# A change to a kernel

A Trainium2 kernel in raw Bass. Each change is traced through the code before it is run; then its result is given, and at the end why.

## The inputs

The reference program's inputs, by name, type and shape:

~~~text
L0_attn_x: float32 [1, 1024, 256]
L0_attn_Wq: float32 [256, 256]
L0_attn_Wk: float32 [64, 256]
L0_attn_Wv: float32 [64, 256]
L0_attn_Wo: float32 [256, 256]
L0_ffn_w_gate: float32 [256, 8]
L0_ffn_w1: float32 [8, 256, 512]
L0_ffn_w3: float32 [8, 256, 512]
L0_ffn_w2: float32 [8, 512, 256]
L1_attn_in_proj_w: float32 [10272, 256]
L1_attn_conv_w: float32 [6144, 1, 4]
L1_attn_conv_b: float32 [6144]
L1_attn_dt_bias: float32 [32]
L1_attn_A_log: float32 [32]
L1_attn_D: float32 [32]
L1_attn_norm_w: float32 [4096]
L1_attn_out_proj_w: float32 [256, 4096]
L1_ffn_w_gate: float32 [256, 1024]
L1_ffn_w_up: float32 [256, 1024]
L1_ffn_w_down: float32 [1024, 256]
~~~

## The kernel

This version passes the check below. Parts that the changes do not touch are left out, as marked.

~~~python
from contextlib import ExitStack
import concourse.bass as bass
from concourse import mybir
F32 = mybir.dt.float32
F32R = mybir.dt.float32r
BF16 = mybir.dt.bfloat16
U32 = mybir.dt.uint32
I32 = mybir.dt.int32
ALU = mybir.AluOpType
ACT = mybir.ActivationFunctionType
AX_X = mybir.AxisListType.X
P = 128
D = 256
S = 1024
TT = S // P
KD = D // P
BANK = 512
LN_EPS = 1e-5
class Space:
    def __init__(self, nc, ctx, prefix):
        self.nc, self.ctx, self.prefix, self.sems = nc, ctx, prefix, []
    def sb(self, name, shape, dt=F32):
        return self.ctx.enter_context(self.nc.sbuf_tensor(f"{self.prefix}_{name}", shape, dt))
    def ps(self, name, shape, dt=F32):
        return self.ctx.enter_context(self.nc.psum_tensor(f"{self.prefix}_{name}", shape, dt))
    def sem(self, name):
        self.sems.append(self.ctx.enter_context(self.nc.semaphore(f"{self.prefix}_{name}")))
        return self.sems[-1]
# ... lines 29 to 47 left out
        last = nc.vector.bn_stats(stats[:, t, :], x[:, t, :])
    return last
class LayerNorm:
    def __init__(self, sp, stats, banks, keep_f32=True, parts=None):
        self.banks = banks
        self.stats = stats
# ... lines 54 to 56 left out
        self.eps = sp.sb("ln_eps", [P, 1])
# ... lines 58 to 68 left out
    PAIRS = TT // 2
# ... lines 70 to 76 left out
        for half in range(2):
# ... lines 78 to 92 left out
        for half in range(2):
# ... lines 94 to 118 left out
EXPERTS = 8
# ... lines 120 to 128 left out
def moe_layer(nc, xres, stats, ident, route, w_gate, w1, w3, w2, rows, sums, pool_dma, tag):
    with ExitStack() as ctx:
        sp = Space(nc, ctx, tag)
# ... lines 132 to 134 left out
        eps = sp.sb("eps", [P, 1])
# ... lines 136 to 151 left out
        more = sp.sb("more_than", [P, EXPERTS, EXPERTS])
        count = sp.sb("items_of", [P, EXPERTS])
        upto = sp.sb("items_up_to", [P, EXPERTS])
        before = sp.sb("items_before", [P, EXPERTS])
# ... lines 156 to 179 left out
        out_ps = [sp.ps(f"out{b}", [P, BANK]) for b in range(2)]
# ... lines 181 to 234 left out
        def _(dve):
            step = 0
            def then(ins):
                nonlocal step
                step += 1
                ins.then_inc(q["router"], 1)
                dve.wait_ge(q["router"], step)
# ... lines 242 to 289 left out
            then(nc.vector.tensor_tensor_scan(upto[:], route["ones"][:, 0:EXPERTS], count[:], 0.0, ALU.mult, ALU.add))
# ... lines 291 to 329 left out
            def weigh(i):
                b = i % 2
                dve.wait_ge(q["out_done"], i + 1)
                if i == 0:
                    dve.wait_ge(q["slot_w_done"], 1)
                if i >= 2:
                    dve.wait_ge(summed, 16 * (i - 1))
                nc.vector.tensor_scalar(y[b][:], out_ps[b][:, 0:D], slot_w[:, i:i + 1], None, ALU.mult).then_inc(q["y_done"], 1)
# ... lines 338 to 498 left out
def attention_layer(nc, xres, stats, ident, cos_t, sin_t, w_qkv, w_o, tag):
    with ExitStack() as ctx:
        sp = Space(nc, ctx, tag)
# ... lines 502 to 529 left out
        turn_ps = sp.ps("turn", [P, 4, P])
# ... lines 531 to 534 left out
        wh, wl = sp.sem("w_hi_done"), sp.sem("w_lo_done")
# ... lines 536 to 546 left out
        fin = sp.sem("added")
# ... lines 548 to 953 left out
def sparse_ffn_layer(nc, xres, stats, ident, w_gate, w_up, w_down, tag, is_last=False):
    with ExitStack() as ctx:
        sp = Space(nc, ctx, tag)
# ... lines 957 to 959 left out
        eps = sp.sb("eps", [P, 1])
# ... lines 961 to 984 left out
        out_ps = sp.ps("out", [P, D])
        w_parts = (("gate", 0), ("up", 0), ("gate", 1), ("up", 1), ("down", 0))
        loaded = {(n, c): sp.sem(f"{n}{c}_loaded") for n, c in w_parts}
        w_hi_done = sp.sem("w_hi_done")
        w_lo_done = {n: sp.sem(f"w_{n}_lo_done") for n in w_names}
        eps_done, mv_done, std_done, rstd_done = (sp.sem(n) for n in ("eps_done", "mv_done", "std_done", "rstd_done"))
        xn_done, x_turned, x_hi_done, x_lo_done = (sp.sem(n) for n in ("xn_done", "x_turned", "x_hi_done", "x_lo_done"))
        gate_done, up_done, silu_done, h_done = (sp.sem(n) for n in ("gate_done", "up_done", "silu_done", "h_done"))
        mag_done, sparse, steps = sp.sem("mag_done"), sp.sem("sparse"), sp.sem("sparsify_steps")
        h_turned, hT_hi_done, hT_lo_done = (sp.sem(n) for n in ("h_turned", "hT_hi_done", "hT_lo_done"))
        out_done, added = sp.sem("out_done"), sp.sem("added")
# ... lines 996 to 1024 left out
        def _(dve):
# ... lines 1026 to 1071 left out
            def add(t):
# ... lines 1073 to 1154 left out
        def _(pe):
            def turn_x(t, b):
# ... lines 1157 to 1161 left out
                last.then_inc(x_turned, 1)
            def ups(t, b, c, between=lambda: None):
# ... lines 1164 to 1167 left out
                for n, bank, done in (("gate", gate_ps[c], gate_done), ("up", up_ps[c], up_done)):
                    if static(t) and t == 0:
                        pe.wait_ge(w_lo_done[n], c + 1)
# ... lines 1171 to 1186 left out
            def down(t):
                pe.wait_ge(hT_lo_done, 2 * t + 2)
                if static(t) and t == 0:
                    pe.wait_ge(w_lo_done["down"], 1)
                else:
                    pe.wait_ge(added, t)
# ... lines 1193 to 1208 left out
HM = 32
PD = 128
NS_ = 128
G = 8
IN = HM * PD
# ... lines 1214 to 1216 left out
NORM_HEADS = IN // G // PD
NC = S // P
NORM_EPS = 1e-6
MASKED = -1e30
def conv_scalar(nc, out, ps, w, bias):
    return nc.scalar.activation(out, ps, ACT.Identity, bias=bias, scale=w(TAPS - 1))
# ... lines 1223 to 1228 stand in the diff
        keep = dict(
            xhi=sp.sb("xnT_hi", [P, KD, S], F32R), xlo=sp.sb("xnT_lo", [P, KD, S], F32R),
            cT=sp.sb("cT", [P, G, S]),
            b_tok=sp.sb("b_tok", [P, G, NC - 1, NS_]),
# ... lines 1233 to 1248 stand in the diff
        dt, ncum, w_conv, b_conv = keep["dt"], keep["ncum"], keep["w_conv"], keep["b_conv"]
        wdt = sp.sb("w_dt", [P, KD, HM])
        wdt_hi = sp.sb("w_dt_hi", [P, KD, HM], F32R)
        wdt_lo = sp.sb("w_dt_lo", [P, KD, HM], F32R)
# ... lines 1253 to 1265 stand in the diff
        pre = [sp.sb(f"conv{n}", [P, S]) for n in range(2)]
        bT = [sp.sb(f"bT{b}", [P, S]) for b in range(2)]
        proj_ps = [sp.ps(f"proj{n}", [P, S]) for n in range(2)]
        turn_ps = [sp.ps(f"turn{n}", [P, 4, P]) for n in range(2)]
        cb_ps = [sp.ps(f"cb{n}", [P, 4, P]) for n in range(2)]
        ln = LayerNorm(sp, stats, [turn_ps_flat(t) for t in turn_ps + cb_ps], keep_f32=False, parts=(keep["xhi"], keep["xlo"]))
        small_in, wdt_in, wdt_split = sp.sem("small_in"), sp.sem("w_dt_in"), sp.sem("w_dt_split")
        w_in = [sp.sem(f"w_in{b}") for b in range(2)]
        w_hi_done, w_lo_done = sp.sem("w_hi_done"), sp.sem("w_lo_done")
# ... lines 1275 to 1280 stand in the diff
        ctx.callback(sp.clear_sems)
        block = ctx.enter_context(nc.Block())
        def edge(g):
            return (isinstance(g, int) and g == 0), (isinstance(g, int) and g == G - 1)
# ... lines 1285 to 1294 left out
        def _(sync):
            sync.dma_start(wdt[:], in_w[:, DT0:DT0 + HM].rearrange("(k p) n -> p k n", p=P)).then_inc(wdt_in, 16)
# ... lines 1297 to 1299 left out
            for dst, src in small:
                sync.dma_start(dst, src).then_inc(small_in, 16)
# ... lines 1302 to 1305 left out
            load(0, 0)
            load(1, 1)
            load_head(sync, in_w, keep["w_raw"], 0, head_in)
            with sync.Fori(0, G // 2 - 1) as i:
# ... lines 1310 to 1330 stand in the diff
            heads = [P, NC, HM]
            n = 0
            def then(ins):
                nonlocal n
                n += 1
                ins.then_inc(step, 1)
                dve.wait_ge(step, n)
            def step_sizes():
# ... lines 1339 to 1344 left out
                then(nc.vector.scalar_tensor_tensor(dt[:], z[:], 0.0, z2[:], ALU.max, ALU.add))
                then(nc.vector.scalar_tensor_tensor(adt[:], dt[:], -1.0, a[:].unsqueeze(1).broadcast_to(heads), ALU.mult, ALU.mult))
            def decays():
                dve.wait_ge(cum_mm, 1)
# ... lines 1349 to 1360 stand in the diff
                tile = HM + G * n + g
                for k in (2, 1, 0):
                    dve.wait_ge(first_tap, 2 * g + n + 1) if k == 2 else dve.wait_ge(tapped, 6 * g + 3 * n + 2 - k)
                    conv_tap(nc, pre[n][:], proj_ps[n][:], w(tile), k).then_inc(tapped, 1)
            def body(g, b):
                taps(g, 0)
                if is_group(g, 1):
                    decays()
                taps(g, 1)
# ... lines 1370 to 1376 stand in the diff
            nc.scalar.copy(wdt_hi[:], wdt[:]).then_inc(wdt_split, 1)
            def high(g, b):
                act.wait_ge(w_in[b], 32 * (g // 2 + 1) if isinstance(g, int) else 16 * (g - b) + 32)
                if not isinstance(g, int) or g >= 2:
                    act.wait_ge(projected, 2 * (g - 1))
                nc.scalar.copy(w_hi[b][:], w_raw[b][:]).then_inc(w_hi_done, 1)
            ln.scalar(nc, before_copies=lambda: high(0, 0))
            act.wait_ge(small_in, 7 * 16)
            def step_sizes():
                act.wait_ge(step, 2)
                nc.scalar.activation(z2[:], z2[:], ACT.Exp).then_inc(act_step, 1)
                act.wait_ge(consts, 1)
                act.wait_ge(act_step, 1)
                nc.scalar.activation(a[:], alog[:], ACT.Exp)
                nc.scalar.activation(z2[:], z2[:], ACT.Ln, bias=ones[:, 0:1]).then_inc(act_step, 1)
            def decays():
                act.wait_ge(step, 6)
                nc.scalar.activation(keep["to_end"][:], z2[:], ACT.Exp)
# ... lines 1395 to 1402 stand in the diff
                if not edge(g)[0]:
                    act.wait_ge(silu_done, 2 * g - 1 + n)
                conv_scalar(nc, pre[n][:].unsqueeze(1), proj_ps[n][:].unsqueeze(1), lambda k: w_conv[:, bass.ds(tile, 1), k],
                            b_conv[:, bass.ds(tile, 1)]).then_inc(first_tap, 1)
            def silu(g, b, n):
                act.wait_ge(tapped, 6 * g + 3 * n + 3)
# ... lines 1409 to 1414 left out
                nc.scalar.activation(out, pre[n][:].unsqueeze(1), ACT.Silu).then_inc(silu_done, 1)
            def copy_b(g):
                for half in range(2):
                    act.wait_ge(b_turned, 2 * g + half + 1)
                    c = 4 - half
                    nc.scalar.copy(b_tok[:, bass.ds(g, 1), 4 * half:4 * half + c, :],
                                   turn_ps[half][:, 0:c, :].unsqueeze(1)).then_inc(b_copied, 1)
            def copy_cb(g):
                for half in range(2):
                    act.wait_ge(cb_mm, 2 * g + half + 1)
                    nc.scalar.copy(cb[:, bass.ds(g, 1), 4 * half:4 * half + 4, :], cb_ps[half][:].unsqueeze(1)).then_inc(cb_copied, 1)
# ... lines 1426 to 1445 left out
            nc.scalar.copy(keep["w_hi"][0][:], keep["w_raw"][:]).then_inc(head_split, 1)
# ... lines 1447 to 1449 left out
        def _(pe):
            ln.tensor(nc, ident)
            def project(g, b, n):
                pe.wait_ge(w_lo_done, g + 1)
                pe.wait_ge(tapped, 6 * g - 3 + 3 * n) if not edge(g)[0] else None
# ... lines 1455 to 1462 left out
            def turn_b(g, b):
                pe.wait_ge(silu_done, 2 * g + 1)
                if is_group(g, 1):
                    pe.wait_ge(cumT_done, 2)
# ... lines 1467 to 1473 left out
            def products(g, b):
                pe.wait_ge(silu_done, 2 * g + 2)
                if not edge(g)[0]:
                    pe.wait_ge(cb_copied, 2 * g)
# ... lines 1478 to 1491 left out
            def running_sums():
                pe.wait_ge(consts, 1)
                pe.wait_ge(step, 4)
                flat = cb_ps[1][:].rearrange("p c n -> p (c n)")
                rhs = adt[:].rearrange("p c h -> p (c h)")
# ... lines 1497 to 1507 stand in the diff
                project(g, b, 0)
                if is_group(g, 1):
                    running_sums()
                if not first:
# ... lines 1512 to 1521 left out
            products(G - 1, 1)
def load_head(sync, in_w, w_raw, n, loaded):
    for m, col in enumerate((X0, 0)):
        src = in_w[:, bass.ds(col + n * PD, PD)].rearrange("(k p) n -> p k n", p=P)
# ... lines 1526 to 1544 stand in the diff
        states = sp.sb("states", [P, NC - 1, PD])
        v = sp.sb("v", [P, NORM_HEADS + 2, S])
        squares = sp.sb("squares", [P, S])
        ones = sp.sb("ones", [P, 2])
        eps = sp.sb("eps", [P, 1])
# ... lines 1550 to 1574 stand in the diff
        PAIRS = TT // 2
        OUT_PAIRS = ((0, None), (1, 2), (3, None), (None, None))
        SUMS = NORM_HEADS - 1
        def is_at(n, k):
            return isinstance(n, int) and n == k
        def after(n, k):
            return not isinstance(n, int) or n >= k
        def v_row(j):
            jn = j % NORM_HEADS
            return jn + 2 if jn >= 2 else 2 * (j // NORM_HEADS) + jn
        def heads(eng, body):
            for n in range(G):
                body(n, n, n // NORM_HEADS)
            with eng.Fori(1, HM // G - 1) as i:
                for j in range(G):
                    body(i * G + j, j, i * (G // NORM_HEADS) + j // NORM_HEADS)
            for n in range(HM - G, HM):
# ... lines 1592 to 1598 stand in the diff
                load_head(sync, in_w, w_raw, n, w_in[b])
            def load_out(gw):
                if after(gw, 1):
                    sync.wait_ge(q["out_mm"], PAIRS * gw)
                src = out_w[bass.ds(gw * NORM_HEADS * PD, NORM_HEADS * PD), :].rearrange("(j p) d -> p j d", p=P)
                sync.dma_start(w_out[:], src).then_inc(w_out_in, 16)
# ... lines 1605 to 1615 stand in the diff
        @block.gpsimd
# ... lines 1617 to 1635 stand in the diff
            def xend_of(n):
                if after(n, 1):
                    pool.wait_ge(q["state_mm"], n)
                for half in range(2):
                    cs = slice(4 * half, min(4 * half + 4, NC - 1))
                    pool.wait_ge(q["xdt_done"], 2 * n + half + 1)
                    nc.gpsimd.tensor_tensor(xend[:, cs, :], xdt[:, cs, :], to_end[:, cs, bass.ds(n, 1)]
                                            .broadcast_to([P, cs.stop - cs.start, PD]), ALU.mult).then_inc(q["xend_done"], 1)
            def sum_squares(n, j, gw):
                jn = j % NORM_HEADS
                if jn:
                    pool.wait_ge(q["squared"], n + 1)
                    pool.wait_ge(q["summed"], SUMS * gw + jn - 1)
                    nc.gpsimd.tensor_tensor(squares[:], squares[:], gs[j % 2][:], ALU.add).then_inc(q["summed"], 1)
            def scale_out(gw):
                pool.wait_ge(w_out_in, 16 * (gw + 1))
                nc.gpsimd.tensor_tensor(w_out[:], w_out[:], norm_w[:, bass.ds(gw * NORM_HEADS, NORM_HEADS)]
                                        .unsqueeze(2).broadcast_to([P, NORM_HEADS, D]), ALU.mult).then_inc(q["w_out_scaled"], 1)
# ... lines 1654 to 1660 stand in the diff
                    cgrow_of(n + 1, (j + 1) % G)
# ... lines 1662 to 1671 stand in the diff
            def w(n):
                return lambda k: w_conv[:, bass.ds(n, 1), k]
            def tap(n, j, k):
                if k == 2:
                    dve.wait_ge(q["first_tap"], n + 1)
                else:
                    dve.wait_ge(q["tapped"], 3 * n + 2 - k)
                conv_tap(nc, xs[j % 2][:], proj_ps[:], w(n), k).then_inc(q["tapped"], 1)
            def scale_x(n):
                for half in range(2):
                    dve.wait_ge(q["x_turned"], 2 * n + half + 1)
                    if after(n, 1):
                        dve.wait_ge(q["state_mm"], n)
                        dve.wait_ge(q["xend_done"], 2 * n)
                    nc.vector.tensor_tensor(xdt[:, 4 * half:4 * half + 4, :], turn_ps[half][:],
                                            dt[:, 4 * half:4 * half + 4, bass.ds(n, 1)].broadcast_to([P, 4, PD]),
                                            ALU.mult).then_inc(q["xdt_done"], 1)
# ... lines 1689 to 1695 stand in the diff
                    dve.wait_ge(q["state_mm"], n + 1)
                    if after(n, 1):
                        dve.wait_ge(q["y_mm"], n)
                    nc.vector.tensor_copy(states[:, 0, :], new).then_inc(q["state_done"], 1)
                else:
                    dve.wait_ge(q["state_done"], (NC - 1) * n + c)
# ... lines 1702 to 1712 stand in the diff
                    dve.wait_ge(q["out_mm"], PAIRS * gw)
                nc.vector.tensor_tensor(v[:, v_row(j), :], xs[b][:], gs[b][:], ALU.mult).then_inc(q["v_done"], 1)
            def copy_sums(gw):
                dve.wait_ge(q["norm_mm"], gw + 1)
                if after(gw, 1):
                    dve.wait_ge(q["std_done"], gw)
                nc.vector.tensor_copy(sums[:], turn_ps[1][:, 3, 0:TT]).then_inc(q["sums_done"], 1)
            def norm(gw):
# ... lines 1721 to 1729 stand in the diff
                    last = nc.vector.scalar_tensor_tensor(xres[:, t, :], out[:, m, :], rnorm[:, t:t + 1],
                                                          xres[:, t, :], ALU.mult, ALU.add)
                last.then_inc(q["added"], 1)
            def body(n, j, gw):
# ... lines 1734 to 1756 stand in the diff
            for k in (2, 1, 0):
                tap(0, 0, k)
            scale_x(0)
            for half in range(2):
# ... lines 1761 to 1764 left out
            for p in range(PAIRS):
                add_out(G - 1, p, tail_ps[p])
                dve.wait_ge(q["added"], PAIRS * (G - 1) + p + 1)
                token_stats(nc, stats, xres, (2 * p, 2 * p + 1))
        @block.scalar
        def _(act):
            def high(n, b):
                act.wait_ge(w_in[b], 32 * ((n + 1) // 2) if isinstance(n, int) else 16 * (n + b))
                if after(n, 2):
                    act.wait_ge(q["gate_projected"], n - 1)
                nc.scalar.copy(w_hi[b][:], w_raw[:]).then_inc(q["w_hi_done"], 1)
            def tap(n, j):
                act.wait_ge(q["x_projected"], n + 1)
                if after(n, 2):
                    act.wait_ge(q["v_done"], n - 1)
                conv_scalar(nc, xs[j % 2][:].unsqueeze(1), proj_ps[:].unsqueeze(1), lambda k: w_conv[:, bass.ds(n, 1), k],
                            b_conv[:, bass.ds(n, 1)]).then_inc(q["first_tap"], 1)
            def x_of(n, j):
                act.wait_ge(q["tapped"], 3 * n + 3)
                nc.scalar.activation(xs[j % 2][:], xs[j % 2][:], ACT.Silu).then_inc(q["x_done"], 1)
            def gate_of(n, j, gw):
                act.wait_ge(q["gate_projected"], n + 1)
                jn2 = (j - 2) % NORM_HEADS
                if after(n, 2):
                    if jn2 == 0:
                        act.wait_ge(q["v_done"], n - 1)
# ... lines 1791 to 1809 stand in the diff
                act.wait_ge(q["v_done"], n + 1)
                if jn == 0 and after(n, 1):
                    act.wait_ge(q["norm_mm"], gw)
                nc.scalar.activation((gs[j % 2] if jn else squares)[:], v[:, v_row(j), :], ACT.Square).then_inc(q["squared"], 1)
            def norm(gw):
                act.wait_ge(q["sums_done"], gw + 1)
                if after(gw, 1):
                    act.wait_ge(q["rnorm_done"], gw)
# ... lines 1818 to 1838 stand in the diff
        @block.tensor
        def _(pe):
            def project(n, j, m):
                b = j % 2
                if m == 0:
                    if after(n, 1):
                        pe.wait_ge(q["w_lo_done"], n)
                    if after(n, 1):
                        pe.wait_ge(q["gate_done"], n)
                else:
                    pe.wait_ge(q["tapped"], 3 * n + 3)
                for half in range(2):
                    cols = slice(half * BANK, (half + 1) * BANK)
                    for k in range(KD):
# ... lines 1853 to 1869 stand in the diff
                    pe.wait_ge(q["sums_done"], gw)
                if after(n, 1):
                    pe.wait_ge(q["state_done"], (NC - 1) * n)
                for half in range(2):
# ... lines 1874 to 1876 left out
                    last.then_inc(q["x_turned"], 1)
            def in_chunks(n):
                if after(n, 1):
                    pe.wait_ge(q["y_done"], n)
                for c in range(NC):
                    if c % 4 == 0:
                        pe.wait_ge(q["weighed"], 2 * n + c // 4 + 1)
                        pe.wait_ge(q["xdt_done"], 2 * n + c // 4 + 1)
                    last = nc.tensor.matmul(y_ps[:, c * P:(c + 1) * P], xdt[:, c, :], decay[:, c, :],
                                            start=(c % 4 == 0), stop=False, skip_group_check=True)
                last.then_inc(q["in_chunk"], 1)
            def new_states(n, g, sums_of):
                for c in range(NC - 1):
                    if c % 4 == 0:
                        pe.wait_ge(q["xend_done"], 2 * n + c // 4 + 1)
# ... lines 1892 to 1895 left out
                last.then_inc(q["state_mm"], 1)
            def from_states(n):
                pe.wait_ge(q["state_done"], (NC - 1) * (n + 1))
                pe.wait_ge(q["cgrow_done"], n + 1)
# ... lines 1900 to 1902 left out
                last.then_inc(q["y_mm"], 1)
            def norm_sums(gw):
                pe.wait_ge(q["summed"], SUMS * (gw + 1))
                for t in range(TT):
# ... lines 1907 to 1920 stand in the diff
                                            w_out[:, jn, :], start=(jn == 0), stop=(jn == NORM_HEADS - 1))
                if m == 1:
                    last.then_inc(q["out_mm"], 1)
            def body(n, j, gw):
                b = (j // NORM_HEADS + 1) % 2
                pairs = OUT_PAIRS[j % NORM_HEADS] if after(gw, 1) else (None, None)
# ... lines 1927 to 1954 stand in the diff
            for p in range(PAIRS):
                for m in range(2):
                    project_out(G - 1, (G - 1) % 2, p, m, tail_ps[p])
                if p == 0:
                    norm_sums(G - 1)
def routing_tables(nc, keep, xres, ident, stats, x, ident_in, triangle, places):
# ... lines 1961 to 1964 left out
    with ExitStack() as ctx:
        sp = Space(nc, ctx, "main")
# ... lines 1967 to 1977 left out
        def _(sync):
            sync.dma_start(xres[:], x.rearrange("b (t p) d -> p (b t) d", p=P)).then_inc(loaded, 16)
            sync.dma_start(ident[:], ident_in).then_inc(loaded, 16)
            sync.dma_start(eights[:], places.partition_broadcast(P)).then_inc(loaded, 16)
            sync.dma_start(upper_f[:], triangle).then_inc(upper_in, 16)
            sync.wait_ge(cleared, 1)
            for n in range(2):
                for scratch in route["dram"][n]:
                    sync.dma_start(scratch[S:ROWS, :], zeros[:]).then_inc(spare_rows, 16)
# ... lines 1987 to 1989 left out
        def _(pool):
            nc.gpsimd.memset(zeros[:], 0.0).then_inc(cleared, 1)
            nc.gpsimd.iota(counted[:], [[1, P]], base=0, channel_multiplier=0).then_inc(made, 1)
            nc.gpsimd.iota(tokens[:], [[0, CHOICES], [P, TT]], base=1, channel_multiplier=1).then_inc(made, 1)
            nc.gpsimd.iota(spares[:], [[0, 1]], base=S + 1, channel_multiplier=1).then_inc(made, 1)
# ... lines 1995 to 2008 left out
def macaron_kernel(nc, x, out, ident_in, triangle, mask, places, cos_t, sin_t, moe_gate, moe_w1, moe_w3, moe_w2,
                   w_qkv, w_o, ffn_gate, ffn_up, ffn_down, in_w, conv_w, conv_b, dt_bias, a_log, d_skip, norm_w, out_w):
    with ExitStack() as ctx:
        sp = Space(nc, ctx, "main")
        xres = sp.sb("residual", [P, TT, D])
        ident = sp.sb("ident", [P, P])
        stats = sp.sb("token_stats", [P, TT, 6])
# ... lines 2016 to 2028 left out
        with nc.Block() as block:
            @block.sync
            def _(sync):
                sync.dma_start(out.rearrange("b (t p) d -> p (b t) d", p=P), xres[:]).then_inc(stored, 16)
# ... lines 2033 to 2039 left out
    half = np.arange(ROT, dtype=np.float32)
# ... lines 2041 to 2071 left out
~~~

## The check

Each version is built for the chip and then run in the instruction-level simulator with its race detector on. The run must end, and the outputs must be finite and agree with the reference within bounds. A version can fail by a data race, a semaphore race, a deadlock, NaN or inf, wrong values, a read of memory that it has not written, or a refusal by the build. The simulator fills memory that was never written with NaN and refuses most reads of bytes that still belong to an earlier tile.

## Change 1, to the kernel above

~~~diff
--- before.py
+++ after.py
@@ -1223,6 +1223,8 @@
 def conv_tap(nc, out, ps, w, k):
     shift = TAPS - 1 - k
     return nc.vector.scalar_tensor_tensor(out[:, shift:], ps[:, :S - shift], w(k), out[:, shift:], ALU.mult, ALU.add)
+def causal(nc, cb, tri, g):
+    nc.gpsimd.tensor_tensor(cb[:, g], cb[:, g], tri[:].unsqueeze(1).broadcast_to([P, NC, P]), ALU.mult)
 def mamba_layer(nc, xres, stats, ident, triangle, mask, in_w, conv_w, conv_b, dt_bias, a_log, d_skip, norm_w, out_w, tag):
     with ExitStack() as ctx:
         sp = Space(nc, ctx, tag)
@@ -1233,16 +1235,18 @@
             cb=sp.sb("cb", [P, G, NC, P]),
             dt=sp.sb("dt", [P, NC, HM]), ncum=sp.sb("neg_cum", [P, NC, HM]),
             to_end=sp.sb("decay_to_end", [P, NC, HM]), chunk_decay=sp.sb("chunk_decay", [P, NC, HM]),
-            cumT=sp.sb("cumT", [P, S], F32R),
+            cum_all=sp.sb("cum_all", [P, S]),
             w_conv=sp.sb("w_conv", [P, CONV_TILES, TAPS]), b_conv=sp.sb("b_conv", [P, CONV_TILES]),
             d_skip=sp.sb("d_skip", [P, HM]), norm_w=sp.sb("norm_w", [P, HM]),
+            tri=sp.sb("triangle", [P, P]),
             w_raw=sp.sb("w_in", [P, KD, 2, P]),
             w_hi=[sp.sb(f"w_in_hi{b}", [P, KD, 2, P], F32R) for b in range(2)],
             w_lo=[sp.sb(f"w_in_lo{b}", [P, KD, 2, P], F32R) for b in range(2)],
         )
-        prepare(nc, xres, stats, ident, triangle, in_w, conv_w, conv_b, dt_bias, a_log, d_skip, norm_w, keep, tag + "_prep")
-        scan_heads(nc, xres, stats, ident, mask, in_w, out_w, keep, tag + "_scan")
-def prepare(nc, xres, stats, ident, triangle, in_w, conv_w, conv_b, dt_bias, a_log, d_skip, norm_w, keep, tag):
+        cums = nc.dram_tensor(f"{tag}_cums", (HM, S), F32).ap()
+        prepare(nc, xres, stats, ident, triangle, in_w, conv_w, conv_b, dt_bias, a_log, d_skip, norm_w, cums, keep, tag + "_prep")
+        scan_heads(nc, xres, stats, ident, in_w, out_w, cums, keep, tag + "_scan")
+def prepare(nc, xres, stats, ident, triangle, in_w, conv_w, conv_b, dt_bias, a_log, d_skip, norm_w, cums, keep, tag):
     with ExitStack() as ctx:
         sp = Space(nc, ctx, tag)
         cT, b_tok, cb = keep["cT"], keep["b_tok"], keep["cb"]
@@ -1253,13 +1257,14 @@
         bias = sp.sb("dt_bias", [P, HM])
         alog = sp.sb("a_log", [P, HM])
         a = sp.sb("a", [P, HM])
-        tri = sp.sb("triangle", [P, P])
+        tri = keep["tri"]
         ones = sp.sb("ones", [P, P])
         z = sp.sb("z", [P, NC, HM])
         z2 = sp.sb("z2", [P, NC, HM])
         adt = sp.sb("a_dt", [P, NC, HM])
         total = sp.sb("total", [P, NC, HM])
-        cstack = sp.sb("cum_stack", [P, NC, P])
+        cum_tok = sp.sb("cum_tok", [P, NC, HM])
+        cum_rows = sp.sb("cum_rows", [HM, S])
         w_raw = [sp.sb(f"w_bc{b}", [P, KD, 2, P]) for b in range(2)]
         w_hi = [sp.sb(f"w_bc_hi{b}", [P, KD, 2, P], F32R) for b in range(2)]
         w_lo = [sp.sb(f"w_bc_lo{b}", [P, KD, 2, P], F32R) for b in range(2)]
@@ -1275,6 +1280,7 @@
         dt_mm, cum_mm, cum_turned = sp.sem("dt_mm"), sp.sem("cum_mm"), sp.sem("cum_turned")
         step, act_step, cumT_done = sp.sem("vector_step"), sp.sem("scalar_step"), sp.sem("cumT_done")
         consts = sp.sem("consts")
+        cums_stored, cum_in = sp.sem("cums_stored"), sp.sem("cum_in")
         head_in, head_split = sp.sem("head_in"), sp.sem("head_split")
         projected, first_tap, tapped, silu_done = (sp.sem(n) for n in ("projected", "first_tap", "tapped", "silu_done"))
         b_turned, b_copied, cb_mm, cb_copied = (sp.sem(n) for n in ("b_turned", "b_copied", "cb_mm", "cb_copied"))
@@ -1310,21 +1316,29 @@
                 for b in range(2):
                     sync.wait_ge(w_lo_done, 2 * i + b + 1)
                     load(2 * i + b + 2, b)
+            sync.wait_ge(cumT_done, 2)
+            sync.dma_start(cums, cum_rows[:]).then_inc(cums_stored, 16)
+            sync.wait_ge(cums_stored, 16)
+            sync.dma_start(keep["cum_all"][:], cums[0, :].partition_broadcast(P)).then_inc(cum_in, 16)
+            sync.wait_ge(cum_in, 16)
         @block.gpsimd
         def _(pool):
             nc.gpsimd.memset(ones[:], 1.0).then_inc(consts, 1)
-            nc.gpsimd.memset(cstack[:], 0.0).then_inc(consts, 1)
             pool.wait_ge(wdt_split, 1)
             nc.gpsimd.tensor_tensor(wdt_lo[:], wdt[:], f32(wdt_hi[:]), ALU.subtract).then_inc(wdt_split, 1)
             def low(g, b):
                 pool.wait_ge(w_hi_done, g + 1)
                 nc.gpsimd.tensor_tensor(w_lo[b][:], w_raw[b][:], f32(w_hi[b][:]), ALU.subtract).then_inc(w_lo_done, 1)
-            with pool.Fori(0, G // 2) as i:
-                for b in range(2):
-                    low(2 * i + b, b)
+            for g in range(G):
+                if g >= 3:
+                    pool.wait_ge(cb_copied, 2 * (g - 2))
+                    causal(nc, cb, tri, g - 3)
+                low(g, g % 2)
             pool.wait_ge(head_split, 1)
             nc.gpsimd.tensor_tensor(keep["w_lo"][0][:], keep["w_raw"][:], f32(keep["w_hi"][0][:]),
                                     ALU.subtract).then_inc(head_split, 1)
+            pool.wait_ge(cb_copied, 2 * (G - 2))
+            causal(nc, cb, tri, G - 3)
         @block.vector
         def _(dve):
             ln.vector(nc, xres)
@@ -1349,12 +1363,10 @@
                 flat = cb_ps[1][:].rearrange("p c n -> p (c n)")
                 cum = flat[:, 0:NC * HM].rearrange("p (c h) -> p c h", h=HM)
                 tot = flat[:, NC * HM:2 * NC * HM].rearrange("p (c h) -> p c h", h=HM)
-                dve.wait_ge(consts, 2)
                 then(nc.vector.tensor_scalar(ncum[:], cum, -1.0, None, ALU.mult))
                 nc.vector.tensor_copy(total[:], tot)
-                nc.vector.tensor_copy(cstack[:, :, 0:HM].bitcast(F32R), cum)
+                nc.vector.tensor_copy(cum_tok[:], cum)
                 then(nc.vector.tensor_tensor(z2[:], tot, ncum[:], ALU.add))
-                then(nc.vector.tensor_tensor(cstack[:, :, HM:2 * HM], cum, cstack[:, :, 0:HM], ALU.subtract))
             def w(tile):
                 return lambda k: w_conv[:, bass.ds(tile, 1), k]
             def taps(g, n):
@@ -1370,7 +1382,7 @@
                 if is_group(g, 0):
                     step_sizes()
             groups(dve, body)
-            dve.wait_ge(step, 7)
+            dve.wait_ge(step, 6)
         @block.scalar
         def _(act):
             act.wait_ge(wdt_in, 16)
@@ -1395,8 +1407,8 @@
                 nc.scalar.activation(keep["chunk_decay"][:], total[:], ACT.Exp)
                 for half in range(2):
                     act.wait_ge(cum_turned, half + 1)
-                    nc.scalar.copy(keep["cumT"][:, half * BANK:(half + 1) * BANK],
-                                   turn_ps[half][:].rearrange("p c n -> p (c n)")).then_inc(cumT_done, 1)
+                    nc.scalar.copy(cum_rows[:, half * BANK:(half + 1) * BANK],
+                                   turn_ps[half][0:HM].rearrange("p c n -> p (c n)")).then_inc(cumT_done, 1)
             def tap(g, n):
                 tile = HM + G * n + g
                 act.wait_ge(projected, 2 * g + n + 1)
@@ -1497,11 +1509,11 @@
                 nc.tensor.matmul(flat[:, 0:NC * HM], tri[:], rhs, start=True, stop=True)
                 nc.tensor.matmul(flat[:, NC * HM:2 * NC * HM], ones[:], rhs, start=True, stop=True).then_inc(cum_mm, 1)
             def turn_sums():
-                pe.wait_ge(step, 7)
+                pe.wait_ge(step, 6)
                 pe.wait_ge(b_copied, 2)
                 for half in range(2):
                     for c in range(4):
-                        last = nc.tensor.transpose(turn_ps[half][:, c, :], cstack[:, 4 * half + c, :], ident)
+                        last = nc.tensor.transpose(turn_ps[half][0:HM, c, :], cum_tok[:, 4 * half + c, :], ident)
                     last.then_inc(cum_turned, 1)
             def body(g, b):
                 first = edge(g)[0]
@@ -1526,19 +1538,19 @@
         sync.dma_start(w_raw[:, :, m, :], src).then_inc(loaded, 16)
 def turn_ps_flat(t):
     return t[:].rearrange("p c n -> p (c n)")
-def scan_heads(nc, xres, stats, ident, mask, in_w, out_w, keep, tag):
+def scan_heads(nc, xres, stats, ident, in_w, out_w, cums, keep, tag):
     with ExitStack() as ctx:
         sp = Space(nc, ctx, tag)
         xhi, xlo, cT, b_tok, cb = (keep[n] for n in ("xhi", "xlo", "cT", "b_tok", "cb"))
         dt, ncum, to_end, chunk_decay = (keep[n] for n in ("dt", "ncum", "to_end", "chunk_decay"))
-        cumT, w_conv, b_conv, d_skip, norm_w = (keep[n] for n in ("cumT", "w_conv", "b_conv", "d_skip", "norm_w"))
+        cum_all, tri = keep["cum_all"], keep["tri"]
+        w_conv, b_conv, d_skip, norm_w = (keep[n] for n in ("w_conv", "b_conv", "d_skip", "norm_w"))
         w_raw, w_hi, w_lo = keep["w_raw"], keep["w_hi"], keep["w_lo"]
         w_out = sp.sb("w_out", [P, NORM_HEADS, D])
         xs = [sp.sb(f"x{b}", [P, S]) for b in range(2)]
         gs = [sp.sb(f"gate{b}", [P, S]) for b in range(2)]
         xdt = sp.sb("x_dt", [P, NC, PD])
         xend = sp.sb("x_to_end", [P, NC - 1, PD])
-        sel = sp.sb("select", [P, P], F32R)
         grow = sp.sb("exp_cum", [P, S])
         cgrow = sp.sb("c_exp_cum", [P, S - P])
         decay = sp.sb("decay", [P, NC, P])
@@ -1550,25 +1562,21 @@
         sums = sp.sb("sums", [P, TT])
         std = sp.sb("std", [P, TT])
         rnorm = sp.sb("rnorm", [P, TT])
-        bmask = sp.sb("mask", [P, P], BF16)
-        bident = sp.sb("ident_bf16", [P, P], BF16)
-        mask_f32 = decay[:, 0, :]
         proj_ps = sp.ps("proj", [P, S])
         turn_ps = [sp.ps(f"turn{n}", [P, 4, P]) for n in range(2)]
         y_ps = sp.ps("y", [P, S])
-        cum_ps = sp.ps("cum", [P, 4, P])
-        out_ps = sp.ps("out", [P, 2, D])
-        tail_ps = [out_ps] + [proj_ps[:, n * BANK:(n + 1) * BANK].rearrange("p (m d) -> p m d", m=2) for n in range(2)]
-        tail_ps.append(cum_ps[:].rearrange("p (m c) n -> p m (c n)", m=2))
-        names = ("w_hi_done", "w_lo_done", "w_out_scaled", "consts", "selected", "x_projected", "first_tap", "tapped",
-                 "x_done", "gate_projected", "gate_done", "x_turned", "xdt_done", "xend_done", "cum_spread",
-                 "grow_done", "cum_masked", "decay_done", "cgrow_done", "weighed", "in_chunk", "state_mm",
+        out_ps = [sp.ps(f"out{b}", [P, 2, D]) for b in range(2)]
+        spare = [proj_ps[:, n * BANK:(n + 1) * BANK].rearrange("p (m d) -> p m d", m=2) for n in range(2)]
+        tail_ps = [out_ps[0], out_ps[1], *spare]
+        names = ("w_hi_done", "w_lo_done", "w_out_scaled", "consts", "x_projected", "first_tap", "tapped",
+                 "x_done", "gate_projected", "gate_done", "x_turned", "xdt_done", "xend_done",
+                 "grow_done", "decay_done", "cgrow_done", "weighed", "masked", "in_chunk", "state_mm",
                  "state_done", "y_mm", "y_done", "v_done", "squared", "summed", "norm_mm", "sums_done", "std_done",
                  "rnorm_done", "out_mm", "added")
         q = {n: sp.sem(n) for n in names}
         w_in = [sp.sem(f"w_in{b}") for b in range(2)]
         w_out_in = sp.sem("w_out_in")
-        mask_in = sp.sem("mask_in")
+        cum_in = sp.sem("cum_in")
         ctx.callback(sp.clear_sems)
         block = ctx.enter_context(nc.Block())
         LAST = HM - 1
@@ -1592,7 +1600,9 @@
                 body(n, n % G, n // NORM_HEADS)
         @block.sync
         def _(sync):
-            sync.dma_start(mask_f32, mask).then_inc(mask_in, 16)
+            def load_cum(n):
+                sync.wait_ge(q["decay_done"], 2 * n)
+                sync.dma_start(cum_all[:].unsqueeze(1), cums[bass.ds(n, 1), :].partition_broadcast(P)).then_inc(cum_in, 16)
             def load(n, b):
                 if after(n, 2):
                     sync.wait_ge(q["w_lo_done"], n - 1)
@@ -1605,11 +1615,13 @@
             for n in range(G):
                 if n:
                     load(n, n % 2)
+                    load_cum(n)
                 if n == NORM_HEADS + 1:
                     load_out(0)
             with sync.Fori(1, HM // G) as i:
                 for j in range(G):
                     load(i * G + j, j % 2)
+                    load_cum(i * G + j)
                     if j % NORM_HEADS == 1:
                         load_out(2 * i - 1 + j // NORM_HEADS)
             load_out(G - 1)
@@ -1617,19 +1629,11 @@
         def _(pool):
             nc.gpsimd.memset(ones[:], 1.0).then_inc(q["consts"], 1)
             nc.gpsimd.memset(eps[:], NORM_EPS).then_inc(q["consts"], 1)
-            nc.gpsimd.tensor_copy(bident[:], ident).then_inc(q["consts"], 1)
-            pool.wait_ge(mask_in, 16)
-            nc.gpsimd.tensor_copy(bmask[:], mask_f32).then_inc(q["consts"], 1)
             def low(n, b):
                 pool.wait_ge(q["w_hi_done"], n)
                 nc.gpsimd.tensor_tensor(w_lo[b][:], w_raw[:], f32(w_hi[b][:]), ALU.subtract).then_inc(q["w_lo_done"], 1)
-            def select(n):
-                if after(n, 1):
-                    pool.wait_ge(q["cum_spread"], 2 * n)
-                nc.gpsimd.tensor_tensor(sel[:], ident[:, bass.ds(n, 1)].broadcast_to([P, P]),
-                                        ident[:, bass.ds(n + HM, 1)].broadcast_to([P, P]), ALU.add).then_inc(q["selected"], 1)
             def cgrow_of(n, g):
-                pool.wait_ge(q["grow_done"], 2 * n + 2)
+                pool.wait_ge(q["grow_done"], n + 1)
                 if after(n, 1):
                     pool.wait_ge(q["y_mm"], n)
                 nc.gpsimd.tensor_tensor(cgrow[:], cT[:, g, P:], grow[:, P:], ALU.mult).then_inc(q["cgrow_done"], 1)
@@ -1654,7 +1658,6 @@
             def body(n, j, gw):
                 if not (is_at(n, LAST) or is_at(n, LAST - 1)):
                     low(n + 2, j % 2)
-                    select(n + 2)
                 if j % NORM_HEADS == NORM_HEADS - 1:
                     scale_out(gw)
                 if not is_at(n, LAST):
@@ -1662,10 +1665,11 @@
                     xend_of(n + 1)
                 sum_squares(n, j, gw)
             low(1, 1)
-            select(0)
             cgrow_of(0, 0)
-            select(1)
             xend_of(0)
+            for g in range(G - 2, G):
+                causal(nc, cb, tri, g)
+            nc.gpsimd.memset(ones[:, 0:1], 1.0).then_inc(q["masked"], 1)
             heads(pool, body)
         @block.vector
         def _(dve):
@@ -1689,7 +1693,10 @@
             def weigh(n, g, half):
                 cs = slice(4 * half, 4 * half + 4)
                 dve.wait_ge(q["decay_done"], 2 * n + half + 1)
-                nc.vector.tensor_tensor(decay[:, cs, :], decay[:, cs, :], cb[:, g, cs, :], ALU.mult).then_inc(q["weighed"], 1)
+                if is_at(n, G - 2):
+                    dve.wait_ge(q["masked"], 1)
+                nc.vector.scalar_tensor_tensor(decay[:, cs, :], decay[:, cs, :], 1.0, cb[:, g, cs, :],
+                                               ALU.min, ALU.mult).then_inc(q["weighed"], 1)
             def scan_state(n, c):
                 new = turn_ps[c // 4][:, c % 4, :]
                 if c == 0:
@@ -1702,11 +1709,13 @@
                     nc.vector.scalar_tensor_tensor(states[:, c, :], states[:, c - 1, :],
                                                    chunk_decay[:, c, bass.ds(n, 1)], new,
                                                    ALU.mult, ALU.add).then_inc(q["state_done"], 1)
-            def finish(n, j, gw):
-                b, jn = j % 2, j % NORM_HEADS
+            def skip(n, j):
+                b = j % 2
                 dve.wait_ge(q["y_mm"], n + 1)
                 nc.vector.scalar_tensor_tensor(xs[b][:], xs[b][:], d_skip[:, bass.ds(n, 1)], y_ps[:],
                                                ALU.mult, ALU.add).then_inc(q["y_done"], 1)
+            def gated(n, j, gw):
+                b, jn = j % 2, j % NORM_HEADS
                 dve.wait_ge(q["y_done"], n + 1)
                 dve.wait_ge(q["gate_done"], n + 1)
                 if jn == 2 and after(gw, 1):
@@ -1721,9 +1730,10 @@
                 dve.wait_ge(q["std_done"], gw + 1)
                 nc.vector.reciprocal(rnorm[:], std[:]).then_inc(q["rnorm_done"], 1)
                 dve.wait_ge(q["rnorm_done"], gw + 1)
-            def add_out(gw, p, out=out_ps):
+            def add_out(gw, p, out=None):
                 if p is None:
                     return
+                out = out_ps[p % 2] if out is None else out
                 dve.wait_ge(q["out_mm"], PAIRS * gw + p + 1)
                 for m in range(2):
                     t = 2 * p + m
@@ -1734,23 +1744,21 @@
                 pairs = OUT_PAIRS[j % NORM_HEADS] if after(gw, 1) else (None, None)
                 more = not is_at(n, LAST)
                 if more:
-                    tap(n + 1, j + 1, 2)
-                    tap(n + 1, j + 1, 1)
+                    for k in (2, 1, 0):
+                        tap(n + 1, j + 1, k)
                 for c in range(NC - 1):
                     scan_state(n, c)
-                    if more and c == 1:
-                        tap(n + 1, j + 1, 0)
-                    if more and c == 3:
-                        weigh(n + 1, (j + 1) % G, 0)
                 if pairs[0] == 0:
                     copy_sums(gw - 1)
                 if pairs[1] is not None:
                     add_out(gw - 1, pairs[0])
                 if more:
-                    weigh(n + 1, (j + 1) % G, 1)
-                finish(n, j, gw)
-                if not is_at(n, LAST):
+                    for half in range(2):
+                        weigh(n + 1, (j + 1) % G, half)
+                skip(n, j)
+                if more:
                     scale_x(n + 1)
+                gated(n, j, gw)
                 if pairs[0] == 0:
                     norm(gw - 1)
                 add_out(gw - 1, pairs[0] if pairs[1] is None else pairs[1])
@@ -1791,19 +1799,17 @@
                     else:
                         act.wait_ge(q["summed"], SUMS * (gw - (j % NORM_HEADS < 2)) + jn2)
                 nc.scalar.activation(gs[j % 2][:], proj_ps[:], ACT.Silu).then_inc(q["gate_done"], 1)
-            def grow_of(n, half):
-                act.wait_ge(q["cum_spread"], 2 * n + half + 1)
+            def grow_of(n):
                 if after(n, 1):
+                    act.wait_ge(cum_in, 16 * n)
                     act.wait_ge(q["cgrow_done"], n)
-                nc.scalar.activation(grow[:, half * BANK:(half + 1) * BANK], cum_ps[:].rearrange("p c n -> p (c n)"),
-                                     ACT.Exp).then_inc(q["grow_done"], 1)
+                nc.scalar.activation(grow[:], cum_all[:], ACT.Exp).then_inc(q["grow_done"], 1)
             def decay_of(n, half):
-                act.wait_ge(q["cum_masked"], 2 * n + half + 1)
                 if after(n, 1):
                     act.wait_ge(q["in_chunk"], n)
-                for c in range(4):
-                    m = 4 * half + c
-                    last = nc.scalar.activation(decay[:, m, :], cum_ps[:, c, :], ACT.Exp, bias=ncum[:, m, bass.ds(n, 1)])
+                for m in range(4 * half, 4 * half + 4):
+                    last = nc.scalar.activation(decay[:, m, :], cum_all[:, m * P:(m + 1) * P], ACT.Exp,
+                                                bias=ncum[:, m, bass.ds(n, 1)])
                 last.then_inc(q["decay_done"], 1)
             def square(n, j, gw):
                 jn = j % NORM_HEADS
@@ -1818,21 +1824,21 @@
                 nc.scalar.activation(std[:], sums[:], ACT.Sqrt, bias=eps[:], scale=1.0 / (NORM_HEADS * PD)).then_inc(q["std_done"], 1)
             def ahead(n, j, gw, norm_of=None):
                 tap(n, j)
+                grow_of(n)
                 for half in range(2):
-                    grow_of(n, half)
                     decay_of(n, half)
-                if norm_of is not None:
-                    norm(norm_of)
                 if after(n, 1) and not is_at(n, LAST):
                     high(n + 1, 1 - j % 2)
                 x_of(n, j)
                 gate_of(n, j, gw)
+                if norm_of is not None:
+                    norm(norm_of)
             def body(n, j, gw):
                 if not is_at(n, LAST):
                     ahead(n + 1, j + 1, gw + (j % NORM_HEADS == NORM_HEADS - 1), gw - 1 if j % NORM_HEADS == 0 and after(n, 1) else None)
                 square(n, j, gw)
             high(1, 1)
-            act.wait_ge(q["consts"], 4)
+            act.wait_ge(q["consts"], 2)
             ahead(0, 0, 0)
             heads(act, body)
             norm(G - 1)
@@ -1853,17 +1859,6 @@
                         last = matmul3(nc, proj_ps[:, cols], (w_hi[b][:, k, m, :], w_lo[b][:, k, m, :]),
                                        (xhi[:, k, cols], xlo[:, k, cols]), start=(k == 0), stop=(k == KD - 1))
                 last.then_inc(q[("x_projected", "gate_projected")[m]], 1)
-            def spread(n, half):
-                if half == 0:
-                    pe.wait_ge(q["selected"], n + 1)
-                if half or after(n, 1):
-                    pe.wait_ge(q["decay_done"], 2 * n + half)
-                nc.tensor.matmul(cum_ps[:].rearrange("p c n -> p (c n)"), sel[:], cumT[:, half * BANK:(half + 1) * BANK],
-                                 start=True, stop=True).then_inc(q["cum_spread"], 1)
-            def mask_out(n, half):
-                pe.wait_ge(q["grow_done"], 2 * n + half + 1)
-                nc.tensor.matmul(cum_ps[:], bident[:], bmask[:].unsqueeze(1).broadcast_to([P, 4, P]),
-                                 start=False, stop=True, skip_group_check=True).then_inc(q["cum_masked"], 1)
             def turn(n, j, gw):
                 pe.wait_ge(q["x_done"], n + 1)
                 if after(gw, 1) and (j - 1) % NORM_HEADS == 0:
@@ -1907,14 +1902,17 @@
                     last = nc.tensor.matmul(turn_ps[1][:, 3, t:t + 1], squares[:, t * P:(t + 1) * P], ones[:, 0:1],
                                             start=True, stop=True)
                 last.then_inc(q["norm_mm"], 1)
-            def project_out(gw, b, p, m, out=out_ps):
+            def project_out(gw, b, p, m, out=None):
                 if p is None:
                     return
                 if p == 0 and m == 0:
                     pe.wait_ge(q["w_out_scaled"], gw + 1)
                     pe.wait_ge(q["v_done"], NORM_HEADS * (gw + 1))
-                if m == 0 and out is out_ps and (p or after(gw, 1)):
-                    pe.wait_ge(q["added"], PAIRS * gw + p)
+                if m == 0 and out is None and (p >= 2 or after(gw, 1)):
+                    pe.wait_ge(q["added"], PAIRS * gw + p - 1)
+                if m == 0 and out is not None and p == 0:
+                    pe.wait_ge(q["added"], PAIRS * gw)
+                out = out_ps[p % 2] if out is None else out
                 cols = slice((2 * p + m) * P, (2 * p + m + 1) * P)
                 for jn in range(NORM_HEADS):
                     last = nc.tensor.matmul(out[:, m, :], v[:, v_row(b * NORM_HEADS + jn), cols],
@@ -1927,28 +1925,19 @@
                 more = not is_at(n, LAST)
                 if more:
                     project(n + 1, j + 1, 0)
-                    spread(n + 1, 0)
                 in_chunks(n)
                 new_states(n, j, gw - 1 if pairs[0] == 0 else None)
+                for m in range(2):
+                    project_out(gw - 1, b, pairs[0], m)
                 if more:
-                    mask_out(n + 1, 0)
-                project_out(gw - 1, b, pairs[0], 0)
-                if more:
-                    spread(n + 1, 1)
-                project_out(gw - 1, b, pairs[0], 1)
-                if more:
-                    mask_out(n + 1, 1)
                     project(n + 1, j + 1, 1)
                 from_states(n)
                 if more:
                     turn(n + 1, j + 1, gw)
                 for m in range(2):
                     project_out(gw - 1, b, pairs[1], m)
-            pe.wait_ge(q["consts"], 4)
+            pe.wait_ge(q["consts"], 2)
             project(0, 0, 0)
-            for half in range(2):
-                spread(0, half)
-                mask_out(0, half)
             project(0, 0, 1)
             turn(0, 0, 0)
             heads(pe, body)
~~~

### Trace

1. Hunks in order.
- New `causal` multiplies `cb[:, g]` by `tri` on GpSimd, in place.
- `keep`: `cumT` becomes `cum_all` [P, S]; `tri` moves in; DRAM tensor `cums` (HM, S) is added.
- `prepare` buffers: `cstack` goes; `cum_tok` and `cum_rows` [32, 1024] come. New semaphores `cums_stored`, `cum_in`.
- `prepare` sync: store `cum_rows`, then broadcast row 0. Pool: unrolled loop with `causal`. DVE: 6 steps instead of 7. Act and PE: 32-partition turn.
- `scan_heads` memory: `sel`, `bmask`, `bident`, `cum_ps` go; `out_ps` becomes two banks; `tail_ps` is rebuilt; `masked` and `cum_in` are added.
- `scan_heads` streams: `load_cum` per head; `select`, `spread`, `mask_out` go; `grow_done` counts one per head; `weigh` takes a min; `finish` splits into `skip` and `gated` around `scale_x`; `norm` on act moves after `gate_of`; `project_out` moves and alternates banks.

2. Space. PSUM in the scan: proj 2 banks, turn 2, y 2, two `out` banks: 8 of 8. SBUF in `prepare`: less `cstack` 4096 bytes per partition, plus `cum_tok` 1024 and `cum_rows` 4096; the triangle only moves. That is +1024. The scan gains `tri` 512 and loses `sel` 512, `bmask` 256, `bident` 256. The growth is small, and the full total cannot be formed from the printed lines.

3. DVE steps in `prepare`. `decays` had three `then` calls ending at 7, so `step_sizes` has four. Now ncum is 5 and z2 is 6. Act waits `step` 6 and PE waits 6. `cum_tok` is written between them with no increment of its own. ScalarE and VectorE queues are strict FIFO by the Trainium skill's PSUM page, and `total` reaches act through the same later step. The z2 step is also the last reader of `cb_ps[1]`, so `turn_sums` still follows every read. `consts` now reaches 1, and the printed waits ask for 1.

4. The turn. `cum_tok[:, c, :]` is [128, 32]; its transpose is [32, 128], which matches `turn_ps[half][0:HM, c, :]`. Act copies 512 columns per half into `cum_rows`, giving row h, column 128c + t. Both halves are done at `cumT_done` 2, which sync waits for. The row 0 load waits `cums_stored` 16, so DRAM is written before it is read.

5. Does `causal` run after its inputs? At g = 3 it waits `cb_copied` 2, which is both halves of group 0; at g = 7 it waits 10 and masks group 4; the last in `prepare` waits 12 and masks group 5. The scan masks 6 and 7, so each group is masked once. `tri` arrives under `small_in`; act waits `7 * 16` before it makes any `cb_copied`, which covers `tri` if it is in that list; the list itself is left out.

6. Can that wait deadlock pool? `low(3)` needs the products of group 0. PE needs `w_lo_done` 1 for group 0, 2 for group 1 and 3 for group 2, all made by `low(0..2)`. The body places `if not first` work after `project(g, b, 0)`, and `products(G - 1, 1)` trails the loop, which fits products one group late. A lag of three leaves room. The act body that calls `copy_cb` is left out.

7. Orientation of the mask. The running sum is `matmul(..., tri[:], rhs)`, thus `tri[s, t]` = 1 for s <= t. `decay` has partition s (bias `ncum`) and column t, and `in_chunks` contracts over s. So `cb[s, t] * tri[s, t]` keeps the past. For s > t the exponent is positive; `ALU.min` with 1.0 precedes `ALU.mult`, so a large or infinite value becomes 1, then is multiplied by 0. An inf may stand in `decay` briefly if a chunk sum passes about 88; the data range is not printed. No inf reaches the product.

8. Last two groups. Pool issues causal 6, causal 7, then the memset with `masked`. DVE waits at n = 6, an integer in the unrolled first eight heads, and stays in order for 7. GpSimd is per-core FIFO and completion needs all eight cores, so the memset's completion follows both products. Does the second memset of `ones` collide? The first memset precedes `consts` 2, then act's `grow_done` 1, then pool's `cgrow_of(0, 0)`. PE reads `ones` after `summed` 3, which pool makes later. Ordered both ways.

   The `causal(G - 3)` at the end of `prepare` carries no increment. The scan's own DVE stream likewise ends in `token_stats` with none and the next layer uses it, so the block's end covers engine work in this code.

9. `cum_all` reuse. `load_cum(1)` waits `decay_done` 2, after head 0's grow and both decays. Act's head 1 waits `cum_in` 16. At n = 8 the numbers are 16 and 128; at n = 31 they are 62 and 496. Only one of these DMAs is ever in flight, so each multiple of 16 means landed data. Shapes: `cum_all[:].unsqueeze(1)` is [P, 1, S], and the broadcast of a [1, S] slice agrees.

10. Sync order. `high(n + 1)` needs `load(n + 1)`, behind `load_cum(n)`, which needs the decays of n - 1; act has issued those and decay n already. `load_out(1)` sits after `load_cum(9)`, which needs decay 8. Pool's `scale_out(1)` is in body 7, and decay 8 needs `in_chunk` 8 (PE body 7) and `cgrow_done` 8 (pool body 6). Nothing waits on `scale_out(1)` there: no cycle.

11. DVE reorder. `scale_x(n + 1)` needs `turn(n + 1)`, hence `from_states(n)`, `project(n + 1, 1)` and `x_of(n + 1)`. Act's `tap(n + 1)` waits `v_done` n, made by `gated(n - 1)`, not `gated(n)`. `turn` waits `sums_done` after `copy_sums`, still earlier in the DVE body. `skip` precedes `scale_x`, and `in_chunks(n + 1)` waits `y_done`. `xs` is read by `gated` after `y_done`.

12. Act's `norm` after `gate_of(n + 1)` needs `project(n + 1, 1)`, behind `project_out` p = 0. That needs `v_done` 4·gw and the scaled weights, both from the preceding head. DVE reaches `norm` after `gated(n)`, needing `gate_done` n + 1, already made. It closes.

13. Output banks for group g: p = 0 waits `added` 4g - 1, the previous pair 2 in the same bank; p = 1 waits 4g, the previous pair 3; p = 2 waits 4g + 1; p = 3 waits 4g + 2. Each is the last reader of that bank. For g = 0, p = 0 and 1 use fresh banks. DVE adds pair 0 in the first body, pairs 1 and 2 in the second, pair 3 in the third; pair 2's matmul waits for pair 0 from the body before. The tail waits 28, then uses both out banks and `proj_ps`, whose last gate read precedes `v_done` 32. No output bank is in use by PE and DVE at the same time.

14. Legality. `causal` stays in SBUF, both `weigh` inputs start at partition 0, and GpSimd touches no PSUM. `grow_of` writes after `cgrow_done` n, and `cgrow_of` waits `grow_done` n + 1.

15. No fault follows from the printed lines. The riskiest new access is the overwrite of `cum_all`, closed by `sync.wait_ge(q["decay_done"], 2 * n)` and `act.wait_ge(cum_in, 16 * n)`. What remains is an inf held briefly in `decay` and the left-out act body. The forecast is a pass.

Verdict before the run: it passes the check (chance of passing: 77 in 100).

### Result

The version produced NaN or inf.

~~~text
NonfiniteError: dt.float32@ssm_cum_all_set:[[1024, 128], [1, 128]]_acted has 1972 nonfinite elements, 12.0361328125%
~~~

## Trying a fix

Step 7 found it: `decay_of` takes Exp before `weigh` clamps. The message's `cum_all` pattern, row step 1024 and one 128-column chunk, is that Exp's input; 1972 of 128 * 128 results overflow. The exponent must be capped at 0 before Exp.

~~~diff
--- before.py
+++ after.py
@@ -1364,8 +1364,8 @@
                 cum = flat[:, 0:NC * HM].rearrange("p (c h) -> p c h", h=HM)
                 tot = flat[:, NC * HM:2 * NC * HM].rearrange("p (c h) -> p c h", h=HM)
-                then(nc.vector.tensor_scalar(ncum[:], cum, -1.0, None, ALU.mult))
+                then(nc.vector.tensor_copy(ncum[:], cum))
                 nc.vector.tensor_copy(total[:], tot)
                 nc.vector.tensor_copy(cum_tok[:], cum)
-                then(nc.vector.tensor_tensor(z2[:], tot, ncum[:], ALU.add))
+                then(nc.vector.tensor_tensor(z2[:], tot, ncum[:], ALU.subtract))
             def w(tile):
                 return lambda k: w_conv[:, bass.ds(tile, 1), k]
@@ -1571,5 +1571,5 @@
         names = ("w_hi_done", "w_lo_done", "w_out_scaled", "consts", "x_projected", "first_tap", "tapped",
                  "x_done", "gate_projected", "gate_done", "x_turned", "xdt_done", "xend_done",
-                 "grow_done", "decay_done", "cgrow_done", "weighed", "masked", "in_chunk", "state_mm",
+                 "grow_done", "clamped", "decay_done", "cgrow_done", "weighed", "masked", "in_chunk", "state_mm",
                  "state_done", "y_mm", "y_done", "v_done", "squared", "summed", "norm_mm", "sums_done", "std_done",
                  "rnorm_done", "out_mm", "added")
@@ -1809,7 +1809,10 @@
                     act.wait_ge(q["in_chunk"], n)
                 for m in range(4 * half, 4 * half + 4):
-                    last = nc.scalar.activation(decay[:, m, :], cum_all[:, m * P:(m + 1) * P], ACT.Exp,
-                                                bias=ncum[:, m, bass.ds(n, 1)])
-                last.then_inc(q["decay_done"], 1)
+                    last = nc.scalar.activation(decay[:, m, :], cum_all[:, m * P:(m + 1) * P], ACT.Relu,
+                                                bias=ncum[:, m, bass.ds(n, 1)], scale=-1.0)
+                last.then_inc(q["clamped"], 1)
+                act.wait_ge(q["clamped"], 2 * n + half + 1)
+                cs = slice(4 * half, 4 * half + 4)
+                nc.scalar.activation(decay[:, cs, :], decay[:, cs, :], ACT.Exp, scale=-1.0).then_inc(q["decay_done"], 1)
             def square(n, j, gw):
                 jn = j % NORM_HEADS
~~~

`ncum` now holds the positive sum, so Relu gives max(cum_s - cum_t, 0) and Exp with scale -1 stays at or below 1; kept entries are unchanged. `clamped` counts 2 per head, to 64, and orders Relu before Exp within the scalar stream. No buffer is added. `z2` keeps its value through subtraction. The risks are a left-out reader of `ncum`, which is unlikely, and a later fault that the overflow hid. Chance of passing: 83 in 100.

The patched version passed the check.

The pass confirms that the overflow came from Exp's input and cures it there; the patched version was not run on a chip. The forecast's "`ncum` now holds the positive sum" is off: it holds the running sum unnegated, which is negative, under the buffer name `neg_cum`. The patch adds one ScalarE pass per half: four Exps become four Relus, a wait and one Exp. The `ALU.min` in `weigh` is now idle and could go.

## Why change 1 failed

The check lists NaN or inf as a failure, and the run shows that this is applied to an intermediate ScalarE result, not to the outputs alone. Before the change, `mask_out` added the mask to `cum_ps` ahead of Exp, so the entries with s > t never reached it with a positive exponent.

On a chip likely only the checker objects: `ALU.min` with 1.0 turns an inf into 1, and the masked `cb` makes it 0. Not run.

The trace in hindsight. Step 7 found the event and dismissed it: "An inf may stand in `decay` briefly" and "No inf reaches the product". It asked only whether the inf got past the product. Step 15 repeated the inf as a leftover and still forecast a pass.

The input range is not printed, but three things pointed to overflow: the removed `mask_out` stood before Exp, the added `ALU.min` with 1.0 has work only where the exponent is positive, and a sum over 128 tokens needs only about 0.7 per token to pass 88.7.

Step 3 leaned on FIFO order for the unmarked `cum_tok` write. The Trainium skill's VectorE page calls the drain between ops a start-to-start gap and not a data-visibility fence, so it adds no proof. The kernel before the change supports the step better: it passed with `total` written without an increment and read by act after the same `step` 6. The patched version passed with the `cum_tok` write still unmarked. The other recounted numbers, 16 and 128, 62 and 496, and +1024 bytes, hold.

To carry over. When a mask moves from before an exponential to after it, bound the exponent over the masked entries too. Where the check refuses inf in intermediates, a later clamp does not save the version.
